# A change to a kernel

A Trainium2 kernel in raw Bass. Each change is traced through the code before it is run; then its result is given, and at the end why.

## The inputs

From the reference program:

~~~python
kernel_name = 'mk_conv_seq_d2_conv_nchw512_r4_6c5825'
~~~

The reference program's inputs, by name, type and shape:

~~~text
x: float32 [32, 128, 32, 32]
L0_conv_gn_w: float32 [128]
L0_conv_gn_b: float32 [128]
L0_conv_qkv_w: float32 [384, 128]
L0_conv_qkv_b: float32 [384]
L0_conv_proj_w: float32 [128, 128]
L0_conv_proj_b: float32 [128]
L1_conv_Wq: float32 [16, 128]
L1_conv_bq: float32 [16]
L1_conv_Wk: float32 [16, 128]
L1_conv_bk: float32 [16]
L1_conv_Wv: float32 [128, 128]
L1_conv_bv: float32 [128]
L1_conv_gamma: float32 [1]
~~~

## The kernel

This version passes the check below.

~~~python
from contextlib import ExitStack
import concourse.bass as bass
from concourse import mybir
F32 = mybir.dt.float32
F16 = mybir.dt.float16
ALU = mybir.AluOpType
ACT = mybir.ActivationFunctionType
AX = mybir.AxisListType
IMAGES = 32
C = 128
N = 1024
HALF = 512
TILES = N // C
PER_HALF = TILES // 2
CQK = C // 8
GROUP = C // 32
EPS = 1e-5
W_UP = 64.0
P_UP = 4096.0
STACK = 96
BN = 6
class Image:
    def __init__(self, pair, parity):
        self.pair, self.p = pair, parity
        self.n = pair * 2 + parity
    def before(self, d):
        q = self.p - d
        return Image(self.pair + q // 2, q % 2)
    def exists(self):
        return not isinstance(self.n, int) or 0 <= self.n < IMAGES
def every_iteration(engine, body):
    for it in range(3):
        body(Image(it // 2, it % 2))
    with engine.Fori(1, IMAGES // 2 - 2) as pair:
        body(Image(pair, 1))
        body(Image(pair + 1, 0))
    for it in range(IMAGES - 3, IMAGES + 3):
        body(Image(it // 2, it % 2))
def build(nc, x, gn_w, gn_b, qkv_w, qkv_b, proj_w, proj_b, Wq, bq, Wk, bk, Wv, bv, gamma, out):
    ctx = ExitStack()
    with ctx:
        def sb(name, shape, dt=F32):
            return ctx.enter_context(nc.sbuf_tensor(name, shape, dt))
        def sem(name):
            return ctx.enter_context(nc.semaphore(name))
        x_img = x.rearrange("b c h w -> b c (h w)")
        out_img = out.rearrange("b c h w -> b c (h w)")
        ident = sb("ident", [C, C])
        group_mean = sb("group_mean", [C, C])
        w_qkv = sb("w_qkv", [C, 3, C])
        w_proj = sb("w_proj", [C, C])
        w_vproj_t = sb("w_proj_t", [C, C])
        w_head = sb("w_head", [C, 3, C], F16)
        w_tail = sb("w_tail", [C, 3, C], F16)
        w1_qk = sb("w1_qk", [2 * CQK, C])
        w1_qk_t = sb("w1_qk_t", [C, STACK])
        w1_v = sb("w1_v", [C, C])
        w1_v_t = sb("w1_v_t", [C, C])
        gnw = sb("gnw", [C, 1])
        gnb = sb("gnb", [C, 1])
        b_q = sb("b_q", [C, 1])
        b_k = sb("b_k", [C, 1])
        b_v = sb("b_v", [C, 1])
        b_proj = sb("b_proj", [C, 1])
        bias0 = sb("bias0", [C, 1])
        b1_qk = sb("b1_qk", [C, 1])
        b1_v = sb("b1_v", [C, 1])
        gam = sb("gam", [C, 1])
        gam_down = sb("gam_down", [C, 1])
        gam_bv = sb("gam_bv", [C, 1])
        x_raw = sb("x_raw", [C, N])
        xb = sb("xb", [C, 2, N])
        stats = sb("stats", [C, 2, BN])
        mv = sb("mv", [C, 2])
        minus_half = sb("minus_half", [C, 1])
        gs = sb("gs", [C, 8])
        h32 = sb("h32", [C, N])
        h_head = sb("h_head", [C, 2, N], F16)
        h_tail = sb("h_tail", [C, 2, N], F16)
        qk32 = sb("qk32", [C, 2, 2, HALF])
        qk_head = sb("qk_head", [C, 2, 2, N], F16)
        qk_tail = sb("qk_tail", [C, 2, 2, N], F16)
        v_head = sb("v_head", [C, TILES, C], F16)
        v_tail = sb("v_tail", [C, TILES, C], F16)
        x1 = sb("x1", [C, 2, N])
        qk1 = sb("qk1", [C, 2, 2, N], F16)
        v1_head = sb("v1_head", [C, TILES, C], F16)
        v1_tail = sb("v1_tail", [C, TILES, C], F16)
        y = sb("y", [C, 2, HALF])
        prob = [sb(f"prob{l}", [C, 2, N]) for l in range(2)]
        nmax = [sb(f"nmax{l}", [C, TILES]) for l in range(2)]
        rsum = [sb(f"rsum{l}", [C, TILES]) for l in range(2)]
        rinv = [sb(f"rinv{l}", [C, TILES]) for l in range(2)]
        pt_head = [sb(f"pt_head{l}", [C, 2, TILES, HALF], F16) for l in range(2)]
        pt_tail = [sb(f"pt_tail{l}", [C, 2, TILES, HALF], F16) for l in range(2)]
        scores = [ctx.enter_context(nc.psum_tensor(f"scores{l}", [C, N], F32)) for l in range(2)]
        turned = [ctx.enter_context(nc.psum_tensor(f"turned{l}", [C, HALF], F32)) for l in range(2)]
        side = [ctx.enter_context(nc.psum_tensor(f"side{l}", [C, HALF], F32)) for l in range(2)]
        setup_loaded = sem("setup_loaded")
        waited = sem("waited")
        waited_dve = sem("waited_dve")
        zeroed = sem("zeroed")
        consts_made = sem("consts_made")
        setup_pe = sem("setup_pe")
        setup_dve = sem("setup_dve")
        x_loaded = [sem(f"x_loaded{p}") for p in range(2)]
        y_stored = [sem(f"y_stored{h}") for h in range(2)]
        gn_dve = sem("gn_dve")
        gn_pe = sem("gn_pe")
        gn_root = sem("gn_root")
        h32_done = sem("h32_done")
        h_head_done = sem("h_head_done")
        h_tail_done = sem("h_tail_done")
        x_biased = sem("x_biased")
        qk_made = sem("qk_made")
        qk_out = sem("qk_out")
        qk_headed = sem("qk_headed")
        qk_tailed = sem("qk_tailed")
        v_made = sem("v_made")
        v_headed = sem("v_headed")
        v_tailed = sem("v_tailed")
        qk1_made = sem("qk1_made")
        qk1_headed = sem("qk1_headed")
        qk1_tailed = sem("qk1_tailed")
        v1_made = sem("v1_made")
        v1_headed = sem("v1_headed")
        v1_tailed = sem("v1_tailed")
        x1_done = sem("x1_done")
        x1_biased = sem("x1_biased")
        y_scaled = sem("y_scaled")
        y_done = sem("y_done")
        scored = [sem(f"scored{l}") for l in range(2)]
        maxed = [sem(f"maxed{l}") for l in range(2)]
        exped = [sem(f"exped{l}") for l in range(2)]
        inverted = [sem(f"inverted{l}") for l in range(2)]
        normed = [sem(f"normed{l}") for l in range(2)]
        transposed = [sem(f"transposed{l}") for l in range(2)]
        pt_headed = [sem(f"pt_headed{l}") for l in range(2)]
        pt_tailed = [sem(f"pt_tailed{l}") for l in range(2)]
        attended = [sem(f"attended{l}") for l in range(2)]
        block = ctx.enter_context(nc.Block())
        GN_STEPS = 10
        SETUP_DVE_ALL = 15
        V_PLACES = ((4, 0), (4, 1))
        QK_PLACES = ((5, 0), (5, 1), (6, 0), (7, 0))
        QK_BANK = (1, 1, 1, 0)
        N_LOADS = 18
        K_SIDE, Q_SIDE = 1, 0
        def tile_of(layer, it, k):
            if layer == 0:
                return it, k
            return (it.before(2), k + 4) if k < 4 else (it.before(1), k - 4)
        def previous_tile(layer, it, k):
            return tile_of(layer, it.before(1), 7) if k == 0 else tile_of(layer, it, k - 1)
        def skip(im):
            return not im.exists()
        @block.sync
        def _(sp):
            col = lambda v: v.rearrange("(p a) -> p a", a=1)
            loads = [(w_qkv[:, j, :], qkv_w[j * C:(j + 1) * C, :]) for j in range(3)]
            loads += [(w_proj[:, :], proj_w), (w1_v[:, :], Wv), (w1_qk[0:CQK, :], Wq),
                      (w1_qk[CQK:2 * CQK, :], Wk), (gnw[:, :], col(gn_w)), (gnb[:, :], col(gn_b)),
                      (b_q[:, :], col(qkv_b[0:C])), (b_k[:, :], col(qkv_b[C:2 * C])),
                      (b_v[:, :], col(qkv_b[2 * C:3 * C])), (b_proj[:, :], col(proj_b)),
                      (b1_v[:, :], col(bv)), (gam[:, :], col(gamma).partition_broadcast(C))]
            sp.dma_start(x_raw[:, :], x_img[0]).then_inc(x_loaded[0], 16)
            for dst, src in loads:
                sp.dma_start(dst, src).then_inc(setup_loaded, 16)
            sp.wait_ge(zeroed, 1)
            for r, src in ((0, bq), (32, bq), (64, bk)):
                sp.dma_start(b1_qk[r:r + CQK, :], col(src)).then_inc(setup_loaded, 16)
            def load_x(im):
                sp.wait_ge(x_biased, im.n)
                sp.wait_ge(h32_done, im.n)
                sp.wait_ge(h_head_done, im.n)
                sp.dma_start(x_raw[:, :], x_img[im.n]).then_inc(x_loaded[im.p], 16)
            def body(it):
                ahead, second, first = it.before(-2), it.before(3), it.before(2)
                if not skip(second):
                    sp.wait_ge(y_done, second.n * 2 + 2)
                    sp.dma_start(out_img[second.n, :, HALF:N], y[:, 1, :]).then_inc(y_stored[1], 16)
                if not skip(ahead):
                    load_x(ahead)
                if not skip(first):
                    sp.wait_ge(y_done, first.n * 2 + 1)
                    sp.dma_start(out_img[first.n, :, 0:HALF], y[:, 0, :]).then_inc(y_stored[0], 16)
            load_x(Image(0, 1))
            every_iteration(sp, body)
            for h in range(2):
                sp.wait_ge(y_stored[h], 16 * IMAGES)
        @block.gpsimd
        def _(pool):
            nc.gpsimd.memset(b1_qk[:, :], 0.0).then_inc(zeroed, 1)
            nc.gpsimd.memset(w1_qk_t[:, :], 0.0).then_inc(consts_made, 1)
            nc.gpsimd.memset(ident[:, :], 0.0).then_inc(consts_made, 1)
            nc.gpsimd.memset(group_mean[:, :], 1.0 / GROUP).then_inc(consts_made, 1)
            pool.wait_ge(consts_made, 3)
            nc.gpsimd.affine_select(out=ident[:, :], in_=ident[:, :], compare_op=ALU.not_equal, fill=1.0,
                                    base=0, pattern=[[-1, C]], channel_multiplier=1).then_inc(consts_made, 1)
            gm = group_mean[:, :].rearrange("p (g e) -> p g e", e=GROUP)
            nc.gpsimd.affine_select(out=gm, in_=gm, compare_op=ALU.is_ge, fill=0.0, base=0,
                                    pattern=[[-GROUP, C // GROUP], [0, GROUP]],
                                    channel_multiplier=1).then_inc(consts_made, 1)
            nc.gpsimd.memset(minus_half[:, :], -0.5).then_inc(consts_made, 1)
            pool.wait_ge(consts_made, 6)
            nc.gpsimd.affine_select(out=gm, in_=gm, compare_op=ALU.is_ge, fill=0.0, base=GROUP - 1,
                                    pattern=[[GROUP, C // GROUP], [0, GROUP]],
                                    channel_multiplier=-1).then_inc(consts_made, 1)
            def stand_apart():
                pool.sem_inc(waited, 1)
            def normalise(layer, it, k):
                im, t = tile_of(layer, it, k)
                if skip(im):
                    return
                pool.wait_ge(inverted[layer], im.n * TILES + t + 1)
                stand_apart()
                nc.gpsimd.tensor_scalar(prob[layer][:, t % 2, :], prob[layer][:, t % 2, :],
                                        rinv[layer][:, t:t + 1], P_UP, ALU.mult,
                                        ALU.mult).then_inc(normed[layer], 1)
            def gn_rsqrt(im):
                pool.wait_ge(gn_dve, im.n * GN_STEPS + 7)
                nc.gpsimd.tensor_tensor(gs[:, 3:4], gs[:, 6:7], minus_half[:, :],
                                        ALU.pow).then_inc(gn_root, 1)
            def h_full(im):
                pool.wait_ge(gn_dve, im.n * GN_STEPS + GN_STEPS)
                if not (isinstance(im.n, int) and im.n == 0):
                    pool.wait_ge(h_tail_done, im.n)
                stand_apart()
                nc.gpsimd.tensor_scalar(h32[:, :], x_raw[:, :], gs[:, 4:5], gs[:, 5:6], ALU.mult,
                                        ALU.add).then_inc(h32_done, 1)
            def h_tail_out(im):
                pool.wait_ge(h_head_done, im.n + 1)
                pool.wait_ge(h32_done, im.n + 1)
                nc.gpsimd.tensor_tensor(h_tail[:, im.p, :], h32[:, :], h_head[:, im.p, :],
                                        ALU.subtract).then_inc(h_tail_done, 1)
            def y_out(im, h):
                cols = slice(h * HALF, (h + 1) * HALF)
                pool.wait_ge(y_scaled, im.n * 2 + h + 1)
                pool.wait_ge(x1_biased, im.n + 1)
                nc.gpsimd.tensor_tensor(y[:, h, :], y[:, h, :], x1[:, im.p, cols],
                                        ALU.add).then_inc(y_done, 1)
            def x_bias(im):
                pool.wait_ge(x_loaded[im.p], im.pair * 16 + 16)
                stand_apart()
                if isinstance(im.n, int) and im.n == 0:
                    pool.wait_ge(setup_dve, SETUP_DVE_ALL)
                if not (isinstance(im.n, int) and im.n < 2):
                    pool.wait_ge(x1_done, im.n * 2 - 2)
                    stand_apart()
                nc.gpsimd.tensor_scalar(xb[:, im.p, :], x_raw[:, :], bias0[:, 0:1], 1.0, ALU.add,
                                        ALU.mult).then_inc(x_biased, 1)
            def qk_split(im, j):
                s, h = (K_SIDE, K_SIDE, Q_SIDE, Q_SIDE)[j], j % 2
                pool.wait_ge(qk_out, im.n * 4 + j + 1)
                stand_apart()
                nc.gpsimd.tensor_scalar(qk_head[:, im.p, s, h * HALF:(h + 1) * HALF], qk32[:, s, h, :],
                                        1.0, 0.0, ALU.mult, ALU.add).then_inc(qk_headed, 1)
                pool.wait_ge(qk_headed, im.n * 4 + j + 1)
                nc.gpsimd.tensor_tensor(qk_tail[:, im.p, s, h * HALF:(h + 1) * HALF], qk32[:, s, h, :],
                                        qk_head[:, im.p, s, h * HALF:(h + 1) * HALF],
                                        ALU.subtract).then_inc(qk_tailed, 1)
            def body(it):
                nxt, l0, l1 = it.before(-1), it.before(1), it.before(2)
                for k in range(8):
                    if k == 4 and not skip(nxt):
                        h_tail_out(nxt)
                    if k == 6 and not skip(nxt):
                        qk_split(nxt, 1)
                    normalise(0, it, k)
                    if k in (5, 6, 7) and not skip(nxt):
                        qk_split(nxt, (0, 2, 3)[k - 5])
                    normalise(1, it, k)
                    if k == 0 and not skip(it.before(3)):
                        y_out(it.before(3), 1)
                    if k == 2 and not skip(l1):
                        pool.wait_ge(v1_made, l1.n * 2 + 2)
                        stand_apart()
                        nc.gpsimd.tensor_scalar(x1[:, l1.p, :], x1[:, l1.p, :], gam_bv[:, 0:1], 1.0,
                                                ALU.add, ALU.mult).then_inc(x1_biased, 1)
                    if k == 2 and not skip(nxt):
                        gn_rsqrt(nxt)
                    if k == 3 and not skip(nxt):
                        h_full(nxt)
                        x_bias(nxt)
                    if k == 4 and not skip(l1):
                        y_out(l1, 0)
            first = Image(0, 0)
            gn_rsqrt(first)
            h_full(first)
            h_tail_out(first)
            for j in range(4):
                qk_split(first, j)
            x_bias(first)
            every_iteration(pool, body)
        @block.scalar
        def _(act):
            def exponent(layer, it, k):
                im, t = tile_of(layer, it, k)
                if skip(im):
                    return
                act.wait_ge(maxed[layer], im.n * TILES + t + 1)
                if not (isinstance(im.n, int) and im.n * TILES + t < 2):
                    act.wait_ge(transposed[layer], (im.n * TILES + t - 1) * 2)
                nc.scalar.activation(prob[layer][:, t % 2, :], scores[layer][:, :], ACT.Exp,
                                     bias=nmax[layer][:, t:t + 1], scale=1.0,
                                     accum_out=rsum[layer][:, t:t + 1]).then_inc(exped[layer], 1)
            def pt_head_out(layer, it, k, h):
                im, t = previous_tile(layer, it, k)
                if skip(im):
                    return
                act.wait_ge(transposed[layer], im.n * 16 + t * 2 + h + 1)
                at = (t % PER_HALF) * C
                nc.scalar.activation(
                    pt_head[layer][:, t // PER_HALF, PER_HALF * h:PER_HALF * (h + 1), at:at + C],
                    turned[layer][:, :].rearrange("p (j n) -> p j n", n=C), ACT.Copy
                ).then_inc(pt_headed[layer], 1)
            def qk_copy_out(im, j):
                s, h = (K_SIDE, K_SIDE, Q_SIDE, Q_SIDE)[j], j % 2
                act.wait_ge(qk_made, im.n * 4 + j + 1)
                if not (isinstance(im.n, int) and im.n == 0):
                    act.wait_ge(qk_tailed, im.n * 4 + j - 3)
                elif j == 0:
                    act.wait_ge(setup_dve, SETUP_DVE_ALL)
                src = side[QK_BANK[j]][:, :]
                bias, scale = (b_q, C ** -0.5 / W_UP) if s == Q_SIDE else (b_k, 1.0 / W_UP)
                nc.scalar.activation(qk32[:, s, h, :], src, ACT.Identity, bias=bias[:, 0:1],
                                     scale=scale).then_inc(qk_out, 1)
            def qk1_head_out(im, h):
                cols = slice(h * HALF, (h + 1) * HALF)
                act.wait_ge(qk1_made, im.n * 2 + h + 1)
                if not (isinstance(im.n, int) and im.n < 2):
                    act.wait_ge(scored[1], im.n * TILES - TILES)
                for out_rows, side_, in_rows in ((slice(0, 64), Q_SIDE, slice(0, 64)),
                                                 (slice(64, 96), K_SIDE, slice(64, 96)),
                                                 (slice(0, 32), K_SIDE, slice(64, 96))):
                    nc.scalar.activation(qk1[out_rows, im.p, side_, cols], side[0][in_rows, :],
                                         ACT.Identity, bias=b1_qk[in_rows, 0:1],
                                         scale=1.0).then_inc(qk1_headed, 1)
            def h_head_out(im):
                act.wait_ge(gn_dve, im.n * GN_STEPS + GN_STEPS)
                if not (isinstance(im.n, int) and im.n < 2):
                    act.wait_ge(v_made, im.n * 2 - 2)
                nc.scalar.activation(h_head[:, im.p, :], x_raw[:, :], ACT.Identity, bias=gs[:, 5:6],
                                     scale=gs[:, 4:5]).then_inc(h_head_done, 1)
            def y_scale(im, h):
                act.wait_ge(attended[1], im.n * 2 + h + 1)
                if not (isinstance(im.n, int) and im.n == 0):
                    act.wait_ge(y_stored[h], im.n * 16)
                nc.scalar.activation(y[:, h, :], side[1][:, :], ACT.Copy,
                                     scale=gam_down[:, 0:1]).then_inc(y_scaled, 1)
            def v_head_out(im, h):
                act.wait_ge(v_made, im.n * 2 + h + 1)
                nc.scalar.activation(v_head[:, PER_HALF * h:PER_HALF * (h + 1), :],
                                     side[0][:, :].rearrange("p (t c) -> p t c", c=C), ACT.Copy,
                                     scale=1.0 / W_UP).then_inc(v_headed, 1)
            def v1_head_out(im, h):
                act.wait_ge(v1_made, im.n * 2 + h + 1)
                nc.scalar.activation(v1_head[:, PER_HALF * h:PER_HALF * (h + 1), :],
                                     side[1][:, :].rearrange("p (t c) -> p t c", c=C),
                                     ACT.Copy).then_inc(v1_headed, 1)
            def extra(it, k, place):
                nxt, l0, l1 = it.before(-1), it.before(1), it.before(2)
                if k in (0, 3) and place == 0 and not skip(l0):
                    qk1_head_out(l0, k // 3)
                if k == 1 and not skip(l1):
                    v1_head_out(l1, place)
                if (k, place) in V_PLACES and not skip(it):
                    v_head_out(it, V_PLACES.index((k, place)))
                if (k, place) in QK_PLACES and not skip(nxt):
                    qk_copy_out(nxt, QK_PLACES.index((k, place)))
            def body(it):
                for k in range(8):
                    pt_head_out(0, it, k, 0)
                    extra(it, k, 0)
                    pt_head_out(1, it, k, 0)
                    exponent(0, it, k)
                    pt_head_out(0, it, k, 1)
                    exponent(1, it, k)
                    extra(it, k, 1)
                    pt_head_out(1, it, k, 1)
                    if k == 0 and not skip(it.before(3)):
                        y_scale(it.before(3), 1)
                    if k == 3 and not skip(it.before(-1)):
                        h_head_out(it.before(-1))
                    if k == 4 and not skip(it.before(2)):
                        y_scale(it.before(2), 0)
            h_head_out(Image(0, 0))
            for j in range(4):
                qk_copy_out(Image(0, 0), j)
            act.wait_ge(setup_loaded, 16 * N_LOADS)
            every_iteration(act, body)
        @block.vector
        def _(dve):
            def row_max(layer, it, k):
                im, t = tile_of(layer, it, k)
                if skip(im):
                    return
                dve.wait_ge(scored[layer], im.n * TILES + t + 1)
                nc.vector.reduce_max(nmax[layer][:, t:t + 1], scores[layer][:, :], AX.X,
                                     negate=True).then_inc(maxed[layer], 1)
            def invert(layer, it, k):
                im, t = tile_of(layer, it, k)
                if skip(im):
                    return
                dve.wait_ge(exped[layer], im.n * TILES + t + 1)
                nc.vector.reciprocal(rinv[layer][:, t:t + 1],
                                     rsum[layer][:, t:t + 1]).then_inc(inverted[layer], 1)
            def pt_tail_out(layer, it, k, h):
                im, t = previous_tile(layer, it, k)
                if skip(im):
                    return
                dve.wait_ge(pt_headed[layer], im.n * 16 + t * 2 + h + 1)
                at = (t % PER_HALF) * C
                part = (slice(None), t // PER_HALF, slice(PER_HALF * h, PER_HALF * (h + 1)),
                        slice(at, at + C))
                nc.vector.tensor_tensor(pt_tail[layer][part],
                                        turned[layer][:, :].rearrange("p (j n) -> p j n", n=C),
                                        pt_head[layer][part], ALU.subtract).then_inc(pt_tailed[layer], 1)
            def gn_first(im, h):
                s = im.n * GN_STEPS
                if h == 0:
                    dve.wait_ge(x_loaded[im.p], im.pair * 16 + 16)
                    if not (isinstance(im.n, int) and im.n == 0):
                        dve.wait_ge(h32_done, im.n)
                        dve.wait_ge(h_head_done, im.n)
                nc.vector.bn_stats(stats[:, h, :], x_raw[:, h * HALF:(h + 1) * HALF]).then_inc(gn_dve, 1)
                if h == 1:
                    dve.wait_ge(gn_dve, s + 2)
                    dve.sem_inc(waited_dve, 1)
                    nc.vector.bn_aggr(mv[:, :], stats[:, :, :]).then_inc(gn_dve, 1)
            def gn_second(im, step):
                s = im.n * GN_STEPS
                if step == 0:
                    dve.wait_ge(gn_dve, s + 3)
                    dve.wait_ge(gn_pe, im.n * 2 + 1)
                    op = nc.vector.tensor_copy(gs[:, 0:1], side[1][:, 0:1])
                elif step == 1:
                    dve.wait_ge(gn_dve, s + 4)
                    op = nc.vector.tensor_tensor(gs[:, 1:2], mv[:, 0:1], gs[:, 0:1], ALU.subtract)
                else:
                    dve.wait_ge(gn_dve, s + 5)
                    op = nc.vector.tensor_scalar(gs[:, 2:3], gs[:, 1:2], gs[:, 1:2], mv[:, 1:2],
                                                 ALU.mult, ALU.add)
                op.then_inc(gn_dve, 1)
            def gn_third(im):
                dve.wait_ge(gn_pe, im.n * 2 + 2)
                nc.vector.tensor_scalar(gs[:, 6:7], side[1][:, 1:2], EPS, 1.0, ALU.add,
                                        ALU.mult).then_inc(gn_dve, 1)
            def gn_fourth(im, step):
                s = im.n * GN_STEPS
                if step == 0:
                    dve.wait_ge(gn_root, im.n + 1)
                    op = nc.vector.tensor_tensor(gs[:, 4:5], gs[:, 3:4], gnw[:, :], ALU.mult)
                elif step == 1:
                    dve.wait_ge(gn_dve, s + 8)
                    op = nc.vector.tensor_tensor(gs[:, 7:8], gs[:, 0:1], gs[:, 4:5], ALU.mult)
                else:
                    dve.wait_ge(gn_dve, s + 9)
                    op = nc.vector.tensor_tensor(gs[:, 5:6], gnb[:, 0:1], gs[:, 7:8], ALU.subtract)
                op.then_inc(gn_dve, 1)
            def qk1_tail_out(im, h):
                cols = slice(h * HALF, (h + 1) * HALF)
                dve.wait_ge(qk1_headed, im.n * 6 + h * 3 + 3)
                nc.vector.scalar_tensor_tensor(out=qk1[64:96, im.p, Q_SIDE, cols], in0=side[0][0:32, :],
                                               scalar=b1_qk[0:32, 0:1], in1=qk1[0:32, im.p, Q_SIDE, cols],
                                               op0=ALU.add, op1=ALU.subtract)
                nc.vector.scalar_tensor_tensor(out=qk1[32:64, im.p, K_SIDE, cols],
                                               in0=side[0][64:96, :], scalar=b1_qk[64:96, 0:1],
                                               in1=qk1[64:96, im.p, K_SIDE, cols], op0=ALU.add,
                                               op1=ALU.subtract).then_inc(qk1_tailed, 1)
            def v_tail_out(im, h):
                dve.wait_ge(v_headed, im.n * 2 + h + 1)
                part = (slice(None), slice(PER_HALF * h, PER_HALF * (h + 1)), slice(None))
                nc.vector.scalar_tensor_tensor(out=v_tail[part],
                                               in0=side[0][:, :].rearrange("p (t c) -> p t c", c=C),
                                               scalar=1.0 / W_UP, in1=v_head[part], op0=ALU.mult,
                                               op1=ALU.subtract).then_inc(v_tailed, 1)
            def v1_tail_out(im, h):
                dve.wait_ge(v1_headed, im.n * 2 + h + 1)
                part = (slice(None), slice(PER_HALF * h, PER_HALF * (h + 1)), slice(None))
                nc.vector.tensor_tensor(v1_tail[part], side[1][:, :].rearrange("p (t c) -> p t c", c=C),
                                        v1_head[part], ALU.subtract).then_inc(v1_tailed, 1)
            def x1_out(im, h):
                cols = slice(h * HALF, (h + 1) * HALF)
                dve.wait_ge(attended[0], im.n * 2 + h + 1)
                dve.wait_ge(x_biased, im.n + 1)
                if not (isinstance(im.n, int) and im.n < 2):
                    dve.wait_ge(y_done, (im.n - 2) * 2 + h + 1)
                nc.vector.scalar_tensor_tensor(out=x1[:, im.p, cols], in0=side[0][:, :], scalar=1.0 / P_UP,
                                               in1=xb[:, im.p, cols], op0=ALU.mult,
                                               op1=ALU.add).then_inc(x1_done, 1)
            dve.wait_ge(setup_loaded, 16 * N_LOADS)
            gn_first(Image(0, 0), 0)
            gn_first(Image(0, 0), 1)
            for step in range(3):
                gn_second(Image(0, 0), step)
            gn_third(Image(0, 0))
            for step in range(3):
                gn_fourth(Image(0, 0), step)
            for j in range(2):
                dve.wait_ge(setup_pe, j + 1)
                nc.vector.tensor_scalar(w_head[:, j, :], scores[0][:, j * C:(j + 1) * C], W_UP, 1.0,
                                        ALU.mult, ALU.mult).then_inc(setup_dve, 1)
                dve.wait_ge(setup_dve, 2 * j + 1)
                nc.vector.scalar_tensor_tensor(out=w_tail[:, j, :], in0=scores[0][:, j * C:(j + 1) * C],
                                               scalar=W_UP, in1=w_head[:, j, :], op0=ALU.mult,
                                               op1=ALU.subtract).then_inc(setup_dve, 1)
            dve.wait_ge(setup_pe, 3)
            nc.vector.tensor_copy(w_vproj_t[:, :], scores[0][:, 2 * C:3 * C]).then_inc(setup_dve, 1)
            dve.wait_ge(setup_pe, 4)
            nc.vector.tensor_copy(w1_v_t[:, :], scores[0][:, 3 * C:4 * C]).then_inc(setup_dve, 1)
            dve.wait_ge(setup_pe, 5)
            dve.wait_ge(consts_made, 1)
            for r, s in ((0, 0), (32, 0), (64, 1)):
                nc.vector.tensor_copy(w1_qk_t[:, r:r + CQK],
                                      scores[1][:, s * CQK:(s + 1) * CQK]).then_inc(setup_dve, 1)
            dve.wait_ge(setup_pe, 6)
            nc.vector.tensor_scalar(w_head[:, 2, :], scores[1][:, 2 * C:3 * C], W_UP, 1.0,
                                    ALU.mult, ALU.mult).then_inc(setup_dve, 1)
            dve.wait_ge(setup_dve, 10)
            nc.vector.scalar_tensor_tensor(out=w_tail[:, 2, :], in0=scores[1][:, 2 * C:3 * C],
                                           scalar=W_UP, in1=w_head[:, 2, :], op0=ALU.mult,
                                           op1=ALU.subtract).then_inc(setup_dve, 1)
            dve.wait_ge(setup_pe, 7)
            nc.vector.tensor_tensor(bias0[:, :], scores[1][:, C:C + 1], b_proj[:, :], ALU.add).then_inc(setup_dve, 1)
            nc.vector.tensor_scalar(gam_down[:, :], gam[:, :], 1.0 / P_UP, 1.0, ALU.mult, ALU.mult).then_inc(setup_dve, 1)
            nc.vector.tensor_tensor(gam_bv[:, :], gam[:, :], b1_v[:, :], ALU.mult).then_inc(setup_dve, 1)
            nc.vector.tensor_scalar(b_q[:, :], b_q[:, :], C ** -0.5, 1.0, ALU.mult, ALU.mult).then_inc(setup_dve, 1)
            def extra(it, k, place):
                nxt, l0, l1 = it.before(-1), it.before(1), it.before(2)
                if k == 1 and not skip(l1):
                    v1_tail_out(l1, place)
                if (k, place) in V_PLACES and not skip(it):
                    v_tail_out(it, V_PLACES.index((k, place)))
            def gn_step(it, k, step):
                if k == 2 and not skip(it.before(-1)):
                    gn_second(it.before(-1), step)
                if k == 3 and not skip(it.before(-1)):
                    gn_fourth(it.before(-1), step)
            def body(it):
                nxt, l0 = it.before(-1), it.before(1)
                for k in range(8):
                    row_max(0, it, k)
                    pt_tail_out(0, it, k, 0)
                    gn_step(it, k, 0)
                    row_max(1, it, k)
                    gn_step(it, k, 1)
                    pt_tail_out(1, it, k, 0)
                    gn_step(it, k, 2)
                    extra(it, k, 0)
                    invert(0, it, k)
                    if k in (0, 3) and not skip(l0):
                        qk1_tail_out(l0, k // 3)
                    pt_tail_out(0, it, k, 1)
                    invert(1, it, k)
                    extra(it, k, 1)
                    if k == 2 and not skip(l0):
                        x1_out(l0, 1)
                    if k == 6 and not skip(it):
                        x1_out(it, 0)
                    pt_tail_out(1, it, k, 1)
                    if k in (5, 7) and not skip(it.before(-2)):
                        gn_first(it.before(-2), k // 6)
                    if k == 2 and not skip(nxt):
                        gn_third(nxt)
            gn_first(Image(0, 1), 0)
            gn_first(Image(0, 1), 1)
            every_iteration(dve, body)
        @block.tensor
        def _(pe):
            mm = nc.tensor.matmul
            def split_product(dst, a_head, a_tail, b_head, b_tail, start=True, stop=True):
                mm(dst, a_head, b_head, start=start, stop=False)
                mm(dst, a_head, b_tail, start=False, stop=False)
                return mm(dst, a_tail, b_head, start=False, stop=stop)
            def score(layer, it, k):
                im, t = tile_of(layer, it, k)
                if skip(im):
                    return
                first = isinstance(im.n, int) and im.n * TILES + t == 0
                if not first:
                    pe.wait_ge(exped[layer], im.n * TILES + t)
                rows = slice(t * C, (t + 1) * C)
                if layer == 0:
                    if t in (0, 4):
                        pe.wait_ge(qk_tailed, im.n * 4 + (3 if t == 0 else 4))
                    for h in range(2):
                        cols = slice(h * HALF, (h + 1) * HALF)
                        last = split_product(scores[0][:, cols],
                                             qk_head[:, im.p, Q_SIDE, rows], qk_tail[:, im.p, Q_SIDE, rows],
                                             qk_head[:, im.p, K_SIDE, cols], qk_tail[:, im.p, K_SIDE, cols])
                else:
                    if t == 0:
                        pe.wait_ge(qk1_tailed, im.n * 2 + 2)
                    for h in range(2):
                        cols = slice(h * HALF, (h + 1) * HALF)
                        last = mm(scores[1][:, cols], qk1[0:STACK, im.p, Q_SIDE, rows],
                                  qk1[0:STACK, im.p, K_SIDE, cols], start=True, stop=True)
                last.then_inc(scored[layer], 1)
            def transpose_half(layer, it, k, h):
                im, t = previous_tile(layer, it, k)
                if skip(im):
                    return
                if h == 0:
                    pe.wait_ge(normed[layer], im.n * TILES + t + 1)
                if not (isinstance(im.n, int) and im.n * 16 + t * 2 + h == 0):
                    pe.wait_ge(pt_tailed[layer], im.n * 16 + t * 2 + h)
                for j in range(PER_HALF):
                    m = (PER_HALF * h + j) * C
                    last = nc.tensor.transpose(turned[layer][:, j * C:(j + 1) * C],
                                               prob[layer][:, t % 2, m:m + C], ident[:, :])
                last.then_inc(transposed[layer], 1)
            def attend(layer, im, h, t):
                if skip(im):
                    return
                if t == 0:
                    pe.wait_ge(pt_tailed[layer], im.n * 16 + 8 * (h + 1))
                    if layer == 0:
                        pe.wait_ge(v_tailed, im.n * 2 + 2)
                        if h == 1:
                            pe.wait_ge(qk1_tailed, im.n * 2 + 1)
                    else:
                        pe.wait_ge(v1_tailed, im.n * 2 + 2)
                        ahead = im.before(-3)
                        if h == 0 and not skip(ahead):
                            pe.wait_ge(gn_dve, ahead.n * GN_STEPS + 7)
                        elif h == 1 and not skip(ahead):
                            pe.wait_ge(qk_out, ahead.n * 4 + 3)
                        elif h == 1:
                            pe.wait_ge(y_scaled, im.n * 2 + 1)
                head, tail = (v_head, v_tail) if layer == 0 else (v1_head, v1_tail)
                last = split_product(side[layer][:, :], head[:, t, :], tail[:, t, :],
                                     pt_head[layer][:, h, t, :], pt_tail[layer][:, h, t, :],
                                     start=(t == 0), stop=(t == TILES - 1))
                if t == TILES - 1:
                    last.then_inc(attended[layer], 1)
            def qk_project(im, j):
                s, h = (K_SIDE, K_SIDE, Q_SIDE, Q_SIDE)[j], j % 2
                first = isinstance(im.n, int) and im.n == 0
                if j == 0:
                    pe.wait_ge(h_tail_done, im.n + 1)
                    pe.wait_ge(h_head_done, im.n + 1)
                    if not skip(im.before(3)):
                        pe.wait_ge(y_scaled, im.n * 2 - 5)
                elif j == 3:
                    if not first:
                        pe.wait_ge(x1_done, im.n * 2 - 1)
                else:
                    pe.wait_ge(qk_out, im.n * 4 + j)
                cols = slice(h * HALF, (h + 1) * HALF)
                split_product(side[QK_BANK[j]][:, :], w_head[:, s, :], w_tail[:, s, :],
                              h_head[:, im.p, cols], h_tail[:, im.p, cols]).then_inc(qk_made, 1)
            def v_project(im, h):
                if h == 0:
                    if not skip(im.before(1)):
                        pe.wait_ge(qk1_tailed, im.n * 2)
                    elif isinstance(im.n, int):
                        pe.wait_ge(setup_dve, SETUP_DVE_ALL)
                        pe.wait_ge(qk_out, 4)
                else:
                    pe.wait_ge(v_tailed, im.n * 2 + 1)
                for j in range(PER_HALF):
                    rows = slice((PER_HALF * h + j) * C, (PER_HALF * h + j + 1) * C)
                    last = split_product(side[0][:, j * C:(j + 1) * C], h_head[:, im.p, rows],
                                         h_tail[:, im.p, rows],
                                         w_head[:, 2, :], w_tail[:, 2, :])
                last.then_inc(v_made, 1)
            def qk1_project(im, h):
                pe.wait_ge(x1_done, im.n * 2 + h + 1)
                if h == 0 and not skip(im.before(-1)):
                    pe.wait_ge(qk_out, im.n * 4 + 8)
                mm(side[0][0:STACK, :], w1_qk_t[:, :], x1[:, im.p, h * HALF:(h + 1) * HALF],
                   start=True, stop=True).then_inc(qk1_made, 1)
            def v1_project(im, h):
                if h == 0:
                    if not skip(im.before(1)):
                        pe.wait_ge(y_scaled, im.n * 2)
                else:
                    pe.wait_ge(v1_tailed, im.n * 2 + 1)
                for j in range(PER_HALF):
                    rows = slice((PER_HALF * h + j) * C, (PER_HALF * h + j + 1) * C)
                    last = mm(side[1][:, j * C:(j + 1) * C], x1[:, im.p, rows], w1_v_t[:, :],
                              start=True, stop=True)
                last.then_inc(v1_made, 1)
            def gn_product(im, step):
                if step == 0:
                    if not skip(im.before(3)):
                        pe.wait_ge(v1_tailed, im.n * 2 - 4)
                    pe.wait_ge(gn_dve, im.n * GN_STEPS + 3)
                    src = mv[:, 0:1]
                else:
                    pe.wait_ge(gn_dve, im.n * GN_STEPS + 6)
                    src = gs[:, 2:3]
                mm(side[1][:, step:step + 1], group_mean[:, :], src, start=True,
                   stop=True).then_inc(gn_pe, 1)
            pe.wait_ge(consts_made, 7)
            pe.wait_ge(setup_loaded, 16 * N_LOADS)
            gn_product(Image(0, 0), 0)
            for j in range(2):
                nc.tensor.transpose(scores[0][:, j * C:(j + 1) * C], w_qkv[:, j, :], ident[:, :]).then_inc(setup_pe, 1)
            nc.tensor.transpose(scores[0][:, 2 * C:3 * C], w_proj[:, :], ident[:, :]).then_inc(setup_pe, 1)
            nc.tensor.transpose(scores[0][:, 3 * C:4 * C], w1_v[:, :], ident[:, :]).then_inc(setup_pe, 1)
            nc.tensor.transpose(scores[1][:, 0:2 * CQK], w1_qk[:, :],
                                ident[0:2 * CQK, 0:2 * CQK]).then_inc(setup_pe, 1)
            gn_product(Image(0, 0), 1)
            pe.wait_ge(setup_dve, 9)
            mm(scores[1][:, 2 * C:3 * C], w_qkv[:, 2, :], w_vproj_t[:, :], start=True, stop=True).then_inc(setup_pe, 1)
            pe.wait_ge(setup_dve, 11)
            mm(scores[1][:, C:C + 1], w_vproj_t[:, :], b_v[:, :], start=True, stop=True).then_inc(setup_pe, 1)
            pe.wait_ge(setup_dve, SETUP_DVE_ALL)
            for j in range(4):
                qk_project(Image(0, 0), j)
            def extra(it, k, place):
                nxt, l0, l1 = it.before(-1), it.before(1), it.before(2)
                if k in (0, 3) and place == 0 and not skip(l0):
                    qk1_project(l0, k // 3)
                if k == 1 and not skip(l1):
                    v1_project(l1, place)
                if k == 2 and not skip(nxt):
                    gn_product(nxt, place)
                if (k, place) in V_PLACES and not skip(it):
                    v_project(it, V_PLACES.index((k, place)))
                if (k, place) in QK_PLACES and not skip(nxt):
                    qk_project(nxt, QK_PLACES.index((k, place)))
            def body(it):
                l0, l1 = it.before(1), it.before(2)
                attends = {0: (1, it.before(3), 1, 4), 1: (0, l0, 1, 0), 2: (0, l0, 1, 4),
                           3: (1, l1, 0, 0), 4: (1, l1, 0, 4), 5: (0, it, 0, 0), 6: (0, it, 0, 4),
                           7: (1, l1, 1, 0)}
                for k in range(8):
                    layer, im, h, t = attends[k]
                    score(0, it, k)
                    transpose_half(0, it, k, 0)
                    attend(layer, im, h, t)
                    extra(it, k, 0)
                    score(1, it, k)
                    transpose_half(1, it, k, 0)
                    attend(layer, im, h, t + 1)
                    transpose_half(0, it, k, 1)
                    attend(layer, im, h, t + 2)
                    attend(layer, im, h, t + 3)
                    extra(it, k, 1)
                    transpose_half(1, it, k, 1)
            every_iteration(pe, body)
_INS = ['x', 'L0_conv_gn_w', 'L0_conv_gn_b', 'L0_conv_qkv_w', 'L0_conv_qkv_b', 'L0_conv_proj_w',
        'L0_conv_proj_b', 'L1_conv_Wq', 'L1_conv_bq', 'L1_conv_Wk', 'L1_conv_bk', 'L1_conv_Wv',
        'L1_conv_bv', 'L1_conv_gamma']
def kernel(**inputs):
    import numpy as _np
    import concourse.bacc as _bacc
    from concourse import mybir as _mybir
    from concourse.bass_utils import run_bass_kernel_spmd as _run
    nc = _bacc.Bacc("TRN2", target_bir_lowering=False, num_devices=1)
    arrays, args = {}, []
    for name in _INS:
        a = _np.ascontiguousarray(inputs[name])
        arrays[f"in_{name}_dram"] = a
        args.append(nc.dram_tensor(f"in_{name}_dram", a.shape, _mybir.dt.from_np(a.dtype), kind="ExternalInput").ap())
    out = nc.dram_tensor("out_dram", inputs['x'].shape, _mybir.dt.float32, kind="ExternalOutput").ap()
    build(nc, *args, out)
    r = _run(nc, [arrays], core_ids=[0])
    return r.results[0]["out_dram"]
~~~

## The check

Each version is built for the chip and then run in the instruction-level simulator with its race detector on. The run must end, and the outputs must be finite and agree with the reference within bounds. A version can fail by a data race, a semaphore race, a deadlock, NaN or inf, wrong values, a read of memory that it has not written, or a refusal by the build. The simulator fills memory that was never written with NaN and refuses most reads of bytes that still belong to an earlier tile.

## Change 1, to the kernel above

~~~diff
--- before.py
+++ after.py
@@ -97,6 +97,7 @@
         turned = [ctx.enter_context(nc.psum_tensor(f"turned{l}", [C, HALF], F32)) for l in range(2)]
         side = [ctx.enter_context(nc.psum_tensor(f"side{l}", [C, HALF], F32)) for l in range(2)]
         setup_loaded = sem("setup_loaded")
+        gn_loaded = sem("gn_loaded")
         waited = sem("waited")
         waited_dve = sem("waited_dve")
         zeroed = sem("zeroed")
@@ -143,8 +144,7 @@
         SETUP_DVE_ALL = 15
         V_PLACES = ((4, 0), (4, 1))
         QK_PLACES = ((5, 0), (5, 1), (6, 0), (7, 0))
-        QK_BANK = (1, 1, 1, 0)
-        N_LOADS = 18
+        N_LOADS = 16
         K_SIDE, Q_SIDE = 1, 0
         def tile_of(layer, it, k):
             if layer == 0:
@@ -152,6 +152,8 @@
             return (it.before(2), k + 4) if k < 4 else (it.before(1), k - 4)
         def previous_tile(layer, it, k):
             return tile_of(layer, it.before(1), 7) if k == 0 else tile_of(layer, it, k - 1)
+        def qk_bank(im, j):
+            return ((1, 0, 1, 0) if isinstance(im.n, int) and im.n == 0 else (1, 1, 1, 0))[j]
         def skip(im):
             return not im.exists()
         @block.sync
@@ -159,10 +161,7 @@
             col = lambda v: v.rearrange("(p a) -> p a", a=1)
             loads = [(w_qkv[:, j, :], qkv_w[j * C:(j + 1) * C, :]) for j in range(3)]
             loads += [(w_proj[:, :], proj_w), (w1_v[:, :], Wv), (w1_qk[0:CQK, :], Wq),
-                      (w1_qk[CQK:2 * CQK, :], Wk), (gnw[:, :], col(gn_w)), (gnb[:, :], col(gn_b)),
-                      (b_q[:, :], col(qkv_b[0:C])), (b_k[:, :], col(qkv_b[C:2 * C])),
-                      (b_v[:, :], col(qkv_b[2 * C:3 * C])), (b_proj[:, :], col(proj_b)),
-                      (b1_v[:, :], col(bv)), (gam[:, :], col(gamma).partition_broadcast(C))]
+                      (w1_qk[CQK:2 * CQK, :], Wk)]
             sp.dma_start(x_raw[:, :], x_img[0]).then_inc(x_loaded[0], 16)
             for dst, src in loads:
                 sp.dma_start(dst, src).then_inc(setup_loaded, 16)
@@ -255,6 +254,8 @@
                 stand_apart()
                 nc.gpsimd.tensor_scalar(qk_head[:, im.p, s, h * HALF:(h + 1) * HALF], qk32[:, s, h, :],
                                         1.0, 0.0, ALU.mult, ALU.add).then_inc(qk_headed, 1)
+                if isinstance(im.n, int) and im.n == 0:
+                    return
                 pool.wait_ge(qk_headed, im.n * 4 + j + 1)
                 nc.gpsimd.tensor_tensor(qk_tail[:, im.p, s, h * HALF:(h + 1) * HALF], qk32[:, s, h, :],
                                         qk_head[:, im.p, s, h * HALF:(h + 1) * HALF],
@@ -288,9 +289,9 @@
             gn_rsqrt(first)
             h_full(first)
             h_tail_out(first)
+            x_bias(first)
             for j in range(4):
                 qk_split(first, j)
-            x_bias(first)
             every_iteration(pool, body)
         @block.scalar
         def _(act):
@@ -320,8 +321,8 @@
                 if not (isinstance(im.n, int) and im.n == 0):
                     act.wait_ge(qk_tailed, im.n * 4 + j - 3)
                 elif j == 0:
-                    act.wait_ge(setup_dve, SETUP_DVE_ALL)
-                src = side[QK_BANK[j]][:, :]
+                    act.wait_ge(setup_dve, 5)
+                src = side[qk_bank(im, j)][:, :]
                 bias, scale = (b_q, C ** -0.5 / W_UP) if s == Q_SIDE else (b_k, 1.0 / W_UP)
                 nc.scalar.activation(qk32[:, s, h, :], src, ACT.Identity, bias=bias[:, 0:1],
                                      scale=scale).then_inc(qk_out, 1)
@@ -384,6 +385,13 @@
                         h_head_out(it.before(-1))
                     if k == 4 and not skip(it.before(2)):
                         y_scale(it.before(2), 0)
+            col = lambda v: v.rearrange("(p a) -> p a", a=1)
+            act.dma_start(gnw[:, :], col(gn_w)).then_inc(gn_loaded, 16)
+            act.dma_start(gnb[:, :], col(gn_b)).then_inc(gn_loaded, 16)
+            for dst, src in ((b_q, col(qkv_b[0:C])), (b_k, col(qkv_b[C:2 * C])),
+                             (b_v, col(qkv_b[2 * C:3 * C])), (b_proj, col(proj_b)), (b1_v, col(bv)),
+                             (gam, col(gamma).partition_broadcast(C))):
+                act.dma_start(dst[:, :], src).then_inc(setup_loaded, 16)
             h_head_out(Image(0, 0))
             for j in range(4):
                 qk_copy_out(Image(0, 0), j)
@@ -489,14 +497,15 @@
                 nc.vector.scalar_tensor_tensor(out=x1[:, im.p, cols], in0=side[0][:, :], scalar=1.0 / P_UP,
                                                in1=xb[:, im.p, cols], op0=ALU.mult,
                                                op1=ALU.add).then_inc(x1_done, 1)
-            dve.wait_ge(setup_loaded, 16 * N_LOADS)
             gn_first(Image(0, 0), 0)
             gn_first(Image(0, 0), 1)
             for step in range(3):
                 gn_second(Image(0, 0), step)
             gn_third(Image(0, 0))
+            dve.wait_ge(gn_loaded, 32)
             for step in range(3):
                 gn_fourth(Image(0, 0), step)
+            dve.wait_ge(setup_loaded, 16 * N_LOADS)
             for j in range(2):
                 dve.wait_ge(setup_pe, j + 1)
                 nc.vector.tensor_scalar(w_head[:, j, :], scores[0][:, j * C:(j + 1) * C], W_UP, 1.0,
@@ -505,6 +514,7 @@
                 nc.vector.scalar_tensor_tensor(out=w_tail[:, j, :], in0=scores[0][:, j * C:(j + 1) * C],
                                                scalar=W_UP, in1=w_head[:, j, :], op0=ALU.mult,
                                                op1=ALU.subtract).then_inc(setup_dve, 1)
+            nc.vector.tensor_scalar(b_q[:, :], b_q[:, :], C ** -0.5, 1.0, ALU.mult, ALU.mult).then_inc(setup_dve, 1)
             dve.wait_ge(setup_pe, 3)
             nc.vector.tensor_copy(w_vproj_t[:, :], scores[0][:, 2 * C:3 * C]).then_inc(setup_dve, 1)
             dve.wait_ge(setup_pe, 4)
@@ -517,7 +527,7 @@
             dve.wait_ge(setup_pe, 6)
             nc.vector.tensor_scalar(w_head[:, 2, :], scores[1][:, 2 * C:3 * C], W_UP, 1.0,
                                     ALU.mult, ALU.mult).then_inc(setup_dve, 1)
-            dve.wait_ge(setup_dve, 10)
+            dve.wait_ge(setup_dve, 11)
             nc.vector.scalar_tensor_tensor(out=w_tail[:, 2, :], in0=scores[1][:, 2 * C:3 * C],
                                            scalar=W_UP, in1=w_head[:, 2, :], op0=ALU.mult,
                                            op1=ALU.subtract).then_inc(setup_dve, 1)
@@ -525,7 +535,6 @@
             nc.vector.tensor_tensor(bias0[:, :], scores[1][:, C:C + 1], b_proj[:, :], ALU.add).then_inc(setup_dve, 1)
             nc.vector.tensor_scalar(gam_down[:, :], gam[:, :], 1.0 / P_UP, 1.0, ALU.mult, ALU.mult).then_inc(setup_dve, 1)
             nc.vector.tensor_tensor(gam_bv[:, :], gam[:, :], b1_v[:, :], ALU.mult).then_inc(setup_dve, 1)
-            nc.vector.tensor_scalar(b_q[:, :], b_q[:, :], C ** -0.5, 1.0, ALU.mult, ALU.mult).then_inc(setup_dve, 1)
             def extra(it, k, place):
                 nxt, l0, l1 = it.before(-1), it.before(1), it.before(2)
                 if k == 1 and not skip(l1):
@@ -563,8 +572,15 @@
                         gn_first(it.before(-2), k // 6)
                     if k == 2 and not skip(nxt):
                         gn_third(nxt)
-            gn_first(Image(0, 1), 0)
-            gn_first(Image(0, 1), 1)
+                    if k == 0 and isinstance(it.n, int) and it.n == 0:
+                        gn_first(nxt, 0)
+                        gn_first(nxt, 1)
+            for j in range(4):
+                s, h = (K_SIDE, K_SIDE, Q_SIDE, Q_SIDE)[j], j % 2
+                part = (slice(None), 0, s, slice(h * HALF, (h + 1) * HALF))
+                dve.wait_ge(qk_headed, j + 1)
+                nc.vector.tensor_tensor(qk_tail[part], qk32[:, s, h, :], qk_head[part],
+                                        ALU.subtract).then_inc(qk_tailed, 1)
             every_iteration(dve, body)
         @block.tensor
         def _(pe):
@@ -637,18 +653,21 @@
             def qk_project(im, j):
                 s, h = (K_SIDE, K_SIDE, Q_SIDE, Q_SIDE)[j], j % 2
                 first = isinstance(im.n, int) and im.n == 0
-                if j == 0:
+                if first and j >= 2:
+                    pe.wait_ge(qk_out, j - 1)
+                elif first and j == 1:
+                    pass
+                elif j == 0:
                     pe.wait_ge(h_tail_done, im.n + 1)
                     pe.wait_ge(h_head_done, im.n + 1)
                     if not skip(im.before(3)):
                         pe.wait_ge(y_scaled, im.n * 2 - 5)
                 elif j == 3:
-                    if not first:
-                        pe.wait_ge(x1_done, im.n * 2 - 1)
+                    pe.wait_ge(x1_done, im.n * 2 - 1)
                 else:
                     pe.wait_ge(qk_out, im.n * 4 + j)
                 cols = slice(h * HALF, (h + 1) * HALF)
-                split_product(side[QK_BANK[j]][:, :], w_head[:, s, :], w_tail[:, s, :],
+                split_product(side[qk_bank(im, j)][:, :], w_head[:, s, :], w_tail[:, s, :],
                               h_head[:, im.p, cols], h_tail[:, im.p, cols]).then_inc(qk_made, 1)
             def v_project(im, h):
                 if h == 0:
@@ -694,18 +713,18 @@
                 mm(side[1][:, step:step + 1], group_mean[:, :], src, start=True,
                    stop=True).then_inc(gn_pe, 1)
             pe.wait_ge(consts_made, 7)
+            gn_product(Image(0, 0), 0)
+            gn_product(Image(0, 0), 1)
             pe.wait_ge(setup_loaded, 16 * N_LOADS)
-            gn_product(Image(0, 0), 0)
             for j in range(2):
                 nc.tensor.transpose(scores[0][:, j * C:(j + 1) * C], w_qkv[:, j, :], ident[:, :]).then_inc(setup_pe, 1)
             nc.tensor.transpose(scores[0][:, 2 * C:3 * C], w_proj[:, :], ident[:, :]).then_inc(setup_pe, 1)
             nc.tensor.transpose(scores[0][:, 3 * C:4 * C], w1_v[:, :], ident[:, :]).then_inc(setup_pe, 1)
             nc.tensor.transpose(scores[1][:, 0:2 * CQK], w1_qk[:, :],
                                 ident[0:2 * CQK, 0:2 * CQK]).then_inc(setup_pe, 1)
-            gn_product(Image(0, 0), 1)
-            pe.wait_ge(setup_dve, 9)
+            pe.wait_ge(setup_dve, 10)
             mm(scores[1][:, 2 * C:3 * C], w_qkv[:, 2, :], w_vproj_t[:, :], start=True, stop=True).then_inc(setup_pe, 1)
-            pe.wait_ge(setup_dve, 11)
+            pe.wait_ge(setup_dve, 12)
             mm(scores[1][:, C:C + 1], w_vproj_t[:, :], b_v[:, :], start=True, stop=True).then_inc(setup_pe, 1)
             pe.wait_ge(setup_dve, SETUP_DVE_ALL)
             for j in range(4):
~~~

### Trace

1. Hunks in order.
 - New semaphore `gn_loaded`.
 - `N_LOADS` 18 to 16; `QK_BANK` becomes `qk_bank(im, j)`, banks (1,0,1,0) for image 0.
 - SP drops eight column loads.
 - Pool `qk_split` returns before the tail when image is 0.
 - Pool `x_bias(first)` moves before the `qk_split` calls.
 - ACT `qk_copy_out` for image 0 waits `setup_dve` 5 instead of 15.
 - ACT issues eight DMAs: two on `gn_loaded`, six on `setup_loaded`.
 - DVE drops its opening `setup_loaded` wait, adds `gn_loaded` 32, and moves the big wait below `gn_fourth`.
 - `b_q` scaling moves up; one `setup_dve` wait goes 10 to 11.
 - DVE `gn_first(Image(0,1))` moves into iteration 0 at the end of k=0; DVE makes image 0's `qk_tail`.
 - PE `qk_project` waits for image 0 change; both `gn_product(0)` calls move up; `setup_dve` waits 9 to 10 and 11 to 12.

2. Load counts. SP: 3 for w_qkv, w_proj, w1_v, two for w1_qk, giving 7, plus three for b1_qk, giving 10. ACT: b_q, b_k, b_v, b_proj, b1_v, gam, giving 6. The total is 16, so 256, and every wait on `setup_loaded` is for 256. The Trainium skill's DMA page warns that partial counts of DMAs sharing a semaphore prove nothing; here only the full total is waited for. The same holds for `gn_loaded`: two DMAs, wait 32. Two issuing queues feeding one semaphore therefore leave no ambiguous wait.

3. Who reads the moved columns before they land? gnw and gnb are read only in `gn_fourth`, after `dve.wait_ge(gn_loaded, 32)`. b_q, b_proj, gam and b1_v are read by DVE after the 256 wait. b_v is read by PE after its own 256 wait. b_k is read by ACT in `qk_copy_out(0,0)`, behind `setup_dve` 5, which DVE reaches only after 256. b1_qk is read by ACT after its own 256 wait.

4. `setup_dve` numbering now: w_head0 1, w_tail0 2, w_head1 3, w_tail1 4, b_q 5, w_vproj_t 6, w1_v_t 7, w1_qk_t 8, 9, 10, w_head2 11, w_tail2 12, bias0 13, gam_down 14, gam_bv 15. DVE's waits of 1 and 3 (`2 * j + 1`) and 11 match the w_head just written. PE's 10 covers w_vproj_t and the DVE reads of `scores[1]` columns 0:32 before PE writes that bank. PE's 12 covers the DVE reads for w_tail2 before column C is written. Total 15 equals `SETUP_DVE_ALL`.

5. ACT's weaker wait: does ACT read anything made after 5? b_q is 5. gam_down (14) is read in `y_scale` after `attended[1]`, and PE passed `setup_dve` 15 long before. `qk_copy_out` itself first waits `qk_made`, also behind 15. So nothing is exposed.

6. Early group norm. DVE `gn_first(0)` waits `x_loaded[0]` 16, then bn_stats gives gn_dve 1, 2 and bn_aggr 3. PE waits `consts_made` 7 (group_mean complete) and gn_dve 3, writes side[1] column 0, gn_pe 1. DVE copies it (4), subtracts (5), squares (6). PE waits 6, so the read of column 0 is over before it writes column 1 in the same bank. `gn_third` waits gn_pe 2, gives 7. Pool's pow waits 7; minus_half is ready by its `consts_made` 6 wait. gn_root 1, then steps 8, 9, 10. None of this needs `setup_loaded`. The next PE write of side[1] is `qk_project(0,0)`, behind `setup_dve` 15, which follows gn_third in DVE order.

7. `qk_project` for image 0. j=0: h_tail_done 1 and h_head_done 1, bank side[1]. j=1: `pass`, bank side[0]; was side[0] touched earlier? Setup uses only scores and side[1], so it is free, and its operands were covered by j=0's waits. j=2: qk_out 1, meaning ACT finished reading side[1]. j=3: qk_out 2, meaning side[0] was read. ACT reads through the same `qk_bank`: qk_made 1..4 maps to 1,0,1,0. ACT on one bank and PE on the other is no collision.
 Next users: side[1] by gn_product(1,0) at iteration 0, k=2, after score t=0 waited qk_tailed 3, which implies qk_out 3. side[0] by v_project(0) after qk_out 4. Both clear.

8. DVE tails of image 0. Pool writes qk_head[:,0,s,half] after qk_out j+1 and increments qk_headed; DVE waits qk_headed j+1, reads `qk32[:, s, h, :]` [C,512] and the head [C,512], writes `qk_tail[part]` [C,512]. The operands are SBUF from partition 0, fp32 and fp16, so they start in the same quadrant. ACT's qk32 write is ordered through Pool's wait. PE score t=0 waits qk_tailed 3 (K halves and Q half 0), t=4 waits 4.

9. Could qk_tailed be met by the wrong engine? DVE makes 1 to 4, Pool makes 5 onward. Pool's first tail is `qk_split(Image(0,1),0)` at k=5, after `normalise(0, it, 0)` waited inverted[0] 1. DVE issues that reciprocal after all four tails, and its queue is strict FIFO; PE's chain also passed qk_tailed 3 and 4 (t=4) with scores that feed Pool's k=4 normalise. So 5 never comes before 4. ACT for image 1 waits qk_tailed 1, 2, 3, 4 for j=0..3 before rewriting the qk32 slot; each proves DVE's read of that slot, and Pool's head read came earlier. Image 2: qk_tailed 5.. from Pool, as numbered before.

10. Pool's `x_bias(first)` before the splits: it waits x_loaded[0] 16 and setup_dve 15. Reaching 15 needs setup_pe 7, and PE's setup needs nothing from Pool beyond consts. PE then needs h_tail_done 1, already issued. No cycle. The reload of x_raw for image 1 waits x_biased 1, h32_done 1, h_head_done 1; bn_stats was finished before gn_dve 10. All four readers are done.

11. Moved `gn_first(Image(0,1))`: at it=0, k=0 end, gn_dve becomes 11, 12, 13; gn_second(1) runs at k=2 needing 13, and PE's gn_product waits 13. Image 2's starts at k=5, 21 onward. The condition `it.n == 0` holds only in the first static iteration; in Fori n is symbolic, so it is false. stats and mv of image 0: bn_aggr was waited (gn_dve 4), PE's mv read by gn_pe 1, DVE's mv read through gn_dve 6 and gn_pe 2. The x_raw reload for image 2 waits h32_done 2, behind gn_dve 20.
 Does DVE's stop for x_loaded[1] block anyone in a loop? SP's needs are met by Pool and ACT work done before their bodies.

12. Middle trip, im.n symbolic: `first` is False, so j=0, j=3 and else branches give the old waits; `qk_bank` gives (1,1,1,0). Image 1, j=3: x1_done 1, from x1_out(0,0) at k=6, DVE, before PE's k=7. Final trips have nxt skipped.

13. DVE body start needs qk_headed 4: Pool needs qk_out 4, ACT needs qk_made 4, PE needs setup_dve 15 and qk_out 2. DVE issued everything for 15 earlier, so the chain ends. Pool, ACT and PE then enter their bodies.

14. Weighing. No fault was found. The riskiest new access is the DVE write of image 0's qk_tail sharing `qk_tailed` with Pool; `dve.wait_ge(qk_headed, j + 1)` orders its operands and Pool's `inverted` wait orders the increments. The residual risk is a detector stricter about a semaphore with two sources. The forecast is a pass.

Verdict before the run: it passes the check (chance of passing: 86 in 100).

### Result

The version failed with a data race.

~~~text
PsumBankConflict: PSUM bank conflict (core 0): DVE READ(scores0) and the earlier PE WRITE(scores0) both use PSUM bank 0, partitions 0-31, and nothing orders them: the earlier instruction is PE instruction #6 and engine DVE is only synchronized with PE instructions through #3.
Prior Instruction I-4372 :  PE Matmult out=[dt.float32@scores0_set+384:[[1024, 128], [1, 128]]] in=[dt.float32@ident_set:[[128, 128], [1, 128]], dt.float32@w1_v_set:[[128, 128], [1, 128]]] start_tensor_calc=True stop_tensor_calc=True is_transpose=True tile_size=(128, 128) tile_position=(0, 0)  update:S[setup_pe]++1
Current Instruction I-2656 : DVE TensorScalarPtr wait:S[setup_pe]>=1 out=[dt.float16@w_head_set:[[384, 128], [1, 128]]] in=[dt.float32@scores0_set:[[1024, 128], [1, 128]], 64, 1] op0=AluOpType.mult reverse0=False op1=AluOpType.mult reverse1=False apply_transpose=False is_tensor_scalar_addr=False is_scalar_tensor_tensor=False is_tensor_tensor_scan=False negate_second_output=False  update:S[setup_dve]++1
~~~

## Trying a fix

The message sets DVE's first `w_head` read of `scores0` against PE instruction #6, the `w1_v` transpose at offset 384. PE issues both `gn_product(Image(0, 0), …)` matmuls first (#1, #2), then transposes `w_qkv` (#3, #4), `w_proj` (#5) and `w1_v` (#6). All four results fill one 2 KiB bank, columns 0 to 511. DVE's `setup_pe` wait of 1 covers only #3. Before the change the second product followed all transposes, so `gn_third`'s `gn_pe` wait of 2 covered them; moving it above them set off the fault. DVE must wait for all four transposes before its first read of the bank. Raising the loop's wait to 4 does this and keeps the early products. `scores1` needs nothing: its reads wait 5, 6 and 7, and PE's later writes wait `setup_dve`.

~~~diff
--- before.py
+++ after.py
@@ -508,5 +508,5 @@
             dve.wait_ge(setup_loaded, 16 * N_LOADS)
             for j in range(2):
-                dve.wait_ge(setup_pe, j + 1)
+                dve.wait_ge(setup_pe, 4)
                 nc.vector.tensor_scalar(w_head[:, j, :], scores[0][:, j * C:(j + 1) * C], W_UP, 1.0,
                                         ALU.mult, ALU.mult).then_inc(setup_dve, 1)
~~~

With `setup_pe` at 4, PE #3 to #6 are complete before DVE first reads bank 0, and PE writes that bank again only after `setup_dve` 15. The transposes wait for loads alone, so no cycle forms, and no count changes. The fifth `setup_pe` increment follows the four counted ones on PE. What remains is a fault hidden behind this one, such as in `qk_tailed` with its two sources; the orders recounted there hold, so a pass is likely. Chance of passing: 88 in 100.

The patched version passed the check.

The pass confirms that ordering `scores0`'s first read after all four transposes ends the conflict, and no other fault showed; the patched version was not run on a chip. This cures the fault and keeps the whole change. It gives up only DVE reads overlapping the later transposes, the unsafe part. The forecast's "The transposes wait for loads alone" is false: PE also passes `consts_made` 7 and `gn_dve` 3 and 6 first. Pool makes the first without waiting for another engine, and DVE reaches the other two before this loop, so no cycle forms.

## Why change 1 failed

The deciding rule is the Trainium skill's, on its PSUM page, and the run bears it out: order two engines' accesses by bank × quadrant, whatever the columns. What protected these lines before was a wait for another product, together with matmuls completing in program order.

On a chip that page's rule is the same: a PE write and a DVE read meeting there raise `PSUM_COLLISION`, and colliding reads mostly return wrong data. Chip timing is not run.

The trace in hindsight. Step 6 followed the moved `gn_product(Image(0, 0), 1)` only through the group norm chain and `side[1]`, and said "None of this needs `setup_loaded`". It never asked what its old place had ordered for DVE's later reads. Step 4 matched DVE's `setup_dve` waits and checked PE's writes to `scores[1]`, but never tested `dve.wait_ge(setup_pe, j + 1)` against the other writers of `scores[0]`. That wait covers the producer of the columns read, which is not enough. The slices `j * C` through `3 * C:4 * C`, with no PE wait between those transposes, showed this before the run. Step 7 applied the bank rule to `side` only. Step 14's residual worry, two engines incrementing `qk_tailed`, is not what the message reports, and the patched version keeps it. Two side claims were false without harm. Step 10 said that PE's setup needs nothing from Pool beyond consts, but PE's wait for `setup_dve` 10 also rests on Pool's `gn_root`, which Pool issues before `x_bias(first)`. Step 12 said "Final trips have nxt skipped", but trips 29 and 30 still project images 30 and 31, with the old waits and banks.

To carry over. When a matmul with a semaphore increment moves ahead of other PE writes, list every consumer wait that it used to satisfy, and recheck each VectorE or ScalarE access to PSUM against all PE writes to the same bank and quadrant, not only those to the same columns.
